# A change to a kernel

A Trainium2 kernel in raw Bass. Each change is traced through the code before it is run; then its result is given, and at the end why.

## The inputs

From the reference program:

~~~python
kernel_name = 'mk_adaln_d1_jaxref_r8_01c4a1'
_drawn_inputs = setup_inputs
def setup_inputs(seed: int=0):
    np.random.seed(seed)
    _w = jnp.asarray
    def _L0_attn_setup():
        import math
        import jax, jax.numpy as jnp
        import numpy as np
        IN_F, OUT_F, HID = (512, 512, 512)
        WINDOW, STRIPES = (6, 3)
        def make_sparse_mask(n_in=IN_F, n_out=OUT_F, window=WINDOW, stripes=STRIPES):
            m = np.zeros((n_in, n_out), dtype=np.float32)
            stride = int(math.sqrt(n_in))
            for k in range(stripes):
                ps = stride * k
                for i in range(0, n_in, window):
                    m[ps + i:ps + i + window, i:i + window] = 1.0
            mb = m.astype(bool)
            return jnp.asarray((mb | mb.T).astype(np.float32))
        key = jax.random.key(seed)
        k1, k2, k3, k4 = jax.random.split(key, 4)
        scale = 1.0 / math.sqrt(IN_F)
        x = jax.random.normal(k1, (8, 96, IN_F), dtype=jnp.float32)
        w1 = jax.random.normal(k2, (HID, IN_F), dtype=jnp.float32) * scale
        w2 = jax.random.normal(k3, (OUT_F, HID), dtype=jnp.float32) * scale
        b2 = jax.random.normal(k4, (OUT_F,), dtype=jnp.float32) * scale
        return {'x': x, 'w1': w1, 'w2': w2, 'b2': b2, 'sparse_mask': make_sparse_mask()}
    _L0_attn_in = _L0_attn_setup()
    def _L0_ffn_setup():
        import jax, jax.numpy as jnp
        import numpy as np
        NUM_EXPERTS = 32
        D_MODEL = 512
        TOP_K = 2
        key = jax.random.key(seed)
        k1, k2, k3, k4 = jax.random.split(key, 4)
        x = jax.random.normal(k1, (2, 256, D_MODEL), dtype=jnp.float32)
        gate_w = jax.random.normal(k2, (NUM_EXPERTS, D_MODEL), dtype=jnp.float32) * 0.02
        expert_w = jax.random.normal(k3, (NUM_EXPERTS, D_MODEL, D_MODEL), dtype=jnp.float32) * 0.02
        expert_b = jax.random.normal(k4, (NUM_EXPERTS, D_MODEL), dtype=jnp.float32) * 0.02
        return {'x': x, 'gate_w': gate_w, 'expert_w': expert_w, 'expert_b': expert_b}
    _L0_ffn_in = _L0_ffn_setup()
    _L0_c = _w((lambda *s: np.random.randn(*s).astype(np.float32) * 0.05)(4, 512))
    _L0_wmod = _w((lambda *s: np.random.randn(*s).astype(np.float32) * 0.05)(512, 6 * 512) * 512 ** (-0.5))
    _d = {'L0_attn_x': _L0_attn_in['x'], 'L0_attn_w1': _L0_attn_in['w1'], 'L0_attn_w2': _L0_attn_in['w2'], 'L0_attn_b2': _L0_attn_in['b2'], 'L0_attn_sparse_mask': _L0_attn_in['sparse_mask'], 'L0_ffn_gate_w': _L0_ffn_in['gate_w'], 'L0_ffn_expert_w': _L0_ffn_in['expert_w'], 'L0_ffn_expert_b': _L0_ffn_in['expert_b'], 'L0_c': _L0_c, 'L0_wmod': _L0_wmod}
    _x0 = _d['L0_attn_x']
    _d['L0_attn_x'] = jax.random.normal(jax.random.fold_in(jax.random.key(seed), 1), (4, 256, 512), dtype=_x0.dtype)
    del _x0
    return _d
def setup_inputs(seed=0):
    import zlib
    import numpy as np
    out = dict(_drawn_inputs(seed))
    spreads = {}
    factors = {'L0_attn_b2': 6.971, 'L0_ffn_expert_b': 8.0}
    for name, (base, spread) in spreads.items():
        noise = np.random.default_rng([zlib.crc32(name.encode()), seed]).standard_normal(out[name].shape)
        drawn = base * np.exp(spread * noise) if base else spread * noise
        out[name] = jnp.asarray(drawn.astype(out[name].dtype))
    for name, factor in factors.items():
        out[name] = (out[name] * factor).astype(out[name].dtype)
    return out
~~~

## The kernel

This version passes the check below. Parts that the changes do not touch are left out, as marked.

~~~python
from contextlib import ExitStack
import concourse.bass as bass
from concourse import mybir
F32 = mybir.dt.float32
F32R = mybir.dt.float32r
I32 = mybir.dt.int32
U32 = mybir.dt.uint32
ALU = mybir.AluOpType
ACT = mybir.ActivationFunctionType
AX_X = mybir.AxisListType.X
P = 128
D = 512
NC = D // P
T = 1024
NT = T // P
NB = 4
PAIR = NT // NB
E = 32
K = 2
NOV = (K * T - 1) // P
NCOL = 48
RING = 8
UNIT = NC * D
FIRST = 8
SPLIT = 2
GA, SB, CB, GB = range(4)
ROW_SA, COL_SA, ROW_CA, COL_CA = range(4)
ROW = {GA: 4, SB: 5, CB: 6, GB: 7}
M_JOBS = 8
Y_RING = 8
AHEAD = 6
EPS = 1e-5
EMPTY = 4096.0
C_ID, C_TRI, C_ONE, C_IOTA = 0, 128, 256, 384
C_UP, C_INC, C_PID = 512, 512 + E + 1, 512 + 2 * E + 1
C_ALL = C_PID + K * NT
def adaln_moe(nc, x, w1, w2t, b2, maskt, gatet, wexp, bexp, ct, wmod, consts, out):
    ctx = ExitStack()
    with ctx:
        def sb(name, shape, dt=F32):
            return ctx.enter_context(nc.sbuf_tensor(name, shape, dt))
        def psum(name, shape):
            return ctx.enter_context(nc.psum_tensor(name, shape, F32))
        def sem(name):
            return ctx.enter_context(nc.semaphore(name))
        h2_rows = nc.dram_tensor("h2_rows", [T, D], F32).ap()
        y_rows = nc.dram_tensor("y_rows", [K * T, D], F32).ap()
        mod_rows = nc.dram_tensor("mod_rows", [4, NB, D], F32).ap()
        raw = sb("raw", [P, RING, UNIT])
        w_hi = sb("w_hi", [P, 2, NC, D], F32R)
        w_lo = sb("w_lo", [P, 2, NC, D], F32R)
# ... lines 52 to 55 left out
        xs = sb("xs", [P, NT, D])
# ... lines 57 to 59 left out
        bc = sb("bc", [P, 4, NB, D])
        g = sb("g", [P, 4, D])
        cst = sb("cst", [P, C_ALL])
        b2_bc = sb("b2_bc", [P, D])
        gate = sb("gate", [P, NC, E])
        c_raw = sb("c_raw", [P, NC, NB])
# ... lines 66 to 71 left out
        mv2 = sb("mv2", [P, NT, 2])
        rstd2 = sb("rstd2", [P, NT])
# ... lines 74 to 78 left out
        before = sb("before", [P, NT + 1, E])
# ... lines 80 to 85 left out
        over_cmp = sb("over_cmp", [E, 16])
        over_expert = sb("over_expert", [1, 16], I32)
        over_count = sb("over_count", [1, 1], I32)
        gather_at = sb("gather_at", [P, NCOL], U32)
        scatter_at = sb("scatter_at", [P, NCOL], U32)
        over_at = sb("over_at", [P, 2], U32)
        mod_tmp = g[0:NB, 2:4, :]
        row_sa, row_ca = bc[0:NB, GB, 2, :], bc[0:NB, GB, 1, :]
        row_of = [bc[0:NB, n, 3, :] for n in range(4)]
        ring_g = [h[:, c, :].bitcast(F32) for h in (attn_hi, attn_lo) for c in range(NC)]
        over_i = act[0:E, 0, 0:2 * P].bitcast(I32).rearrange("p (a m) -> p a m", a=2)
        over = act[0:E, 0, 2 * P:3 * P]
        place_f = act[:, 0, 3 * P:3 * P + 6 * K * NT].rearrange("p (a k n) -> p a k n", a=6, k=K)
# ... lines 99 to 115 left out
        ps_t = psum("ps_t", [P, 4, 512])
        ps_y = psum("ps_y", [P, 2, 512])
        ps_m = psum("ps_m", [P, 2, 512])
        ident = cst[:, C_ID:C_ID + P]
        tri = cst[:, C_TRI:C_TRI + P]
        ones = cst[:, C_ONE:C_ONE + P]
        iota = cst[:, C_IOTA:C_IOTA + P]
        upper = cst[0:E, C_UP:C_UP + E + 1]
        upper_inc = cst[0:E, C_INC:C_INC + E]
        pair_id = cst[:, C_PID:C_PID + K * NT].rearrange("p (k n) -> p k n", k=K)
        consts_landed = sem("consts_landed")
        params_landed = sem("params_landed")
        raw_landed = [sem(f"raw_landed{s}") for s in range(RING)]
        x_landed = [sem(f"x_landed{s}") for s in range(2)]
        mask_landed = sem("mask_landed")
        h2_written = [sem(f"h2_written{s}") for s in range(2)]
        bexp_landed = sem("bexp_landed")
        silu_done = sem("silu_done")
        hi_ready = sem("hi_ready")
        lo_ready = sem("lo_ready")
        m_done = sem("m_done")
        m_read = sem("m_read")
        gains_ready = sem("gains_ready")
        mod_stored = [sem(f"mod_stored{n}") for n in range(4)]
        mod_landed = [sem(f"mod_landed{n}") for n in range(4)]
        col_ready = sem("col_ready")
        attn_done = sem("attn_done")
# ... lines 143 to 159 left out
        h2_ready = sem("h2_ready")
# ... lines 161 to 175 left out
        place_ready = sem("place_ready")
        row_hot_ready = sem("row_hot_ready")
        col_one_ready = sem("col_one_ready")
# ... lines 179 to 205 left out
        ov_turn = sem("ov_turn")
        ov_done = sem("ov_done")
        rows_complete = sem("rows_complete")
        rows_landed = [sem(f"rows_landed{n}") for n in range(NT)]
        second_ready = sem("second_ready")
        sum_ready = sem("sum_ready")
        out_ready = [sem(f"out_ready_{w}") for w in ("pool", "dve")]
        stored = sem("stored")
        dve_chain = sem("dve_chain")
        pool_chain = sem("pool_chain")
        def unit_source(j):
            if j >= 2:
                return wmod.rearrange("(p c) n -> p c n", c=NC)[:, :, (j - 2) * D:(j - 1) * D]
            return (w1, w2t)[j].rearrange("(p c) n -> p c n", c=NC)
        def slot3(s):
            return raw[:, s, :].rearrange("p (c n) -> p c n", c=NC)
        block = ctx.enter_context(nc.Block())
        @block.sync
        def _(sp):
            sp.dma_start(c_raw[:], ct.rearrange("p (c b) -> p c b", c=NC)).then_inc(consts_landed, 16)
            sp.dma_start(cst[:], consts).then_inc(consts_landed, 16)
            def load_unit(j):
                sp.dma_start(slot3(j), unit_source(j)).then_inc(raw_landed[j], 16)
            load_unit(0)
            load_unit(1)
            sp.dma_start(g[:], maskt.rearrange("p (c n) -> p c n", c=NC)).then_inc(mask_landed, 16)
            x_v = x.rearrange("(n p) d -> p n d", p=P)
            for s in range(2):
                n = slice(s * NT // 2, (s + 1) * NT // 2)
                sp.dma_start(xs[:, n, :], x_v[:, n, :]).then_inc(x_landed[s], 16)
            load_unit(2)
            load_unit(3)
            sp.dma_start(b2_bc[:], b2.rearrange("(a n) -> a n", a=1).broadcast_to([P, D])
# ... lines 239 to 242 left out
            def load_expert(e, u):
                sp.dma_start(raw[:, u, :], wexp[bass.ds(e, 1), :, :].rearrange("a p n -> (a p) n")
                             ).then_inc(raw_landed[u], 16)
            def store_h2(n):
                sp.wait_ge(h2_ready, n + 1)
                sp.dma_start(h2_rows[n * P:(n + 1) * P, :], h2[:, n % 2, :]).then_inc(h2_written[n % 2], 16)
            for u in range(SPLIT):
                sp.wait_ge(lo_ready, 2 * u + 2)
                load_expert(u, u)
            def store_mod(n):
                if n in (GA, GB):
                    sp.wait_ge(gains_ready, 1 + (n == GB))
                else:
                    sp.wait_ge(m_read, ROW[n] + 1)
                sp.dma_start(mod_rows[n], row_of[n]).then_inc(mod_stored[n], 16)
            def broadcast(n):
                sp.wait_ge(mod_stored[n], 16)
                sp.dma_start(bc[:, n, :, :].rearrange("p b d -> p (b d)"),
                             mod_rows[n:n + 1].rearrange("a b d -> a (b d)").broadcast_to([P, NB * D])
                             ).then_inc(mod_landed[n], 16)
            def reload(u, job):
                sp.wait_ge(m_done, job + 1)
                load_expert(u, u)
            reload(2, ROW_SA)
# ... lines 267 to 275 left out
            broadcast(CB)
            for n in range(NT // 2):
                store_h2(n)
            reload(7, ROW[GB])
            for n in range(NT // 2, NT):
                store_h2(n)
            store_mod(GB)
            broadcast(GB)
            with sp.Fori(1, E // RING) as i:
                for u in range(RING):
                    sp.wait_ge(lo_ready, i * (2 * RING) + 2 * (SPLIT + u + 1 - RING))
                    load_expert(i * RING + u, u)
            sp.wait_ge(owner_ready, 2)
            count = sp.value_load(over_count[0:1, 0:1], min_val=0, max_val=NOV)
            sp.wait_ge(lo_ready, 2 * (SPLIT + E))
            with sp.If(count > 0):
                with sp.Fori(0, NOV) as q:
# ... lines 293 to 304 left out
            y_v = y_rows.rearrange("(k n p) d -> n p k d", p=P, k=K)
            for n in range(NT):
                sp.dma_start(raw[:, n, 0:K * D].rearrange("p (k d) -> p k d", k=K), y_v[n]
                             ).then_inc(rows_landed[n], 16)
            out_v = out.rearrange("b (a p) d -> (b a) p d", p=P)
            for n in range(NT):
                sp.wait_ge(out_ready[n % 2], n // 2 + 1)
                sp.dma_start(out_v[n], xs[:, n, :]).then_inc(stored, 16)
            sp.wait_ge(stored, 16 * NT)
        @block.scalar
        def _(a):
            s = nc.scalar
            a.wait_ge(consts_landed, 2 * 16)
            s.activation(c_silu[:], c_raw[:], ACT.Silu).then_inc(silu_done, 1)
            def split_hi(u, slot, h):
                c = slice(2 * h, 2 * h + 2)
                s.copy(w_hi[:, u % 2, c, :], slot3(slot)[:, c, :]).then_inc(hi_ready, 1)
            def read_m(job, dst, src):
                a.wait_ge(m_done, job + 1)
                s.copy(dst, src).then_inc(m_read, 1)
            def read_row(job, dst):
                read_m(job, dst, ps_m[0:NB, job % 2, :])
            def read_col(job, n):
                read_m(job, mod_col[:, n, :, :].rearrange("p c b -> p (c b)"), ps_m[:, job % 2, 0:NC * NB])
            def modulate(n):
                a.wait_ge(t_done, n + 1)
                if n == 0:
                    a.wait_ge(col_ready, 1)
                b = n // PAIR
                nt = norm[:, n % 2, :].rearrange("p (c m) -> p c m", c=NC)
                for c in range(NC):
                    s.activation(nt[:, c, :], ps_t[:, n % 2, c * P:(c + 1) * P], ACT.Identity,
                                 bias=mod_col[:, 0, c, b:b + 1], scale=mod_col[:, 1, c, b:b + 1]
                                 ).then_inc(ht_ready, 1)
                if n >= 2:
                    a.wait_ge(y_done, n - 1)
                a.wait_ge(ht_ready, NC * (n + 1))
                s.copy(ht_hi[:, :, (n % 2) * P:(n % 2 + 1) * P], nt).then_inc(ht_hi_done, 1)
            def gelu(n):
                a.wait_ge(y_read, n + 1)
                s.activation(act[:, n % 2, :], act[:, n % 2, :], ACT.Gelu).then_inc(gelu_done, 1)
            def copy_h2t(n):
                a.wait_ge(t2_done, n + 1)
                if n >= 2:
                    a.wait_ge(logits_done, n - 1)
                s.copy(g[:, n % 2, :], ps_t[:, 2 + n % 2, :]).then_inc(h2t_ready, 1)
            def expert_hi(e0, u, h):
                if isinstance(e0, int) and e0 + u < 2:
                    a.wait_ge(attn_done, NC)
                else:
                    a.wait_ge((half_used, expert_done)[h], e0 + u)
                if h == 0:
                    a.wait_ge(raw_landed[u % RING], e0 * 2 + 16 * (2 + u // RING))
                split_hi(u, u % RING, h)
            for u in range(SPLIT):
                a.wait_ge(raw_landed[u], 16)
                split_hi(u, u, 0)
                split_hi(u, u, 1)
            for c in range(NC):
                a.wait_ge(attn_read, c + 1)
                s.copy(attn_hi[:, c, :], h2[:, c % 2, :]).then_inc(attn_hi_done, 1)
            read_row(ROW_SA, row_sa)
            read_col(COL_SA, 0)
            read_row(ROW_CA, row_ca)
            read_col(COL_CA, 1)
            modulate(0)
            modulate(1)
            read_row(ROW[GA], row_of[GA])
            modulate(2)
            gelu(0)
            read_row(ROW[SB], row_of[SB])
            modulate(3)
            gelu(1)
            read_row(ROW[CB], row_of[CB])
            modulate(4)
            gelu(2)
            modulate(5)
            gelu(3)
            modulate(6)
            gelu(4)
            copy_h2t(0)
            modulate(7)
            gelu(5)
            copy_h2t(1)
            expert_hi(0, 0, 0)
            expert_hi(0, 0, 1)
            gelu(6)
            copy_h2t(2)
            gelu(7)
            copy_h2t(3)
            expert_hi(0, 1, 0)
            expert_hi(0, 1, 1)
            read_row(ROW[GB], row_of[GB])
            copy_h2t(4)
            copy_h2t(5)
            copy_h2t(6)
            copy_h2t(7)
            a.wait_ge(x2_ready, NT)
# ... lines 403 to 405 left out
            for h in range(2):
                a.wait_ge(share_t_done, h + 1)
                s.copy(share_t[:, h * 512:(h + 1) * 512], ps_t[0:E, 2 + h, :]).then_inc(share_t_read, 1)
            def rows_hi(e0, u):
                a.wait_ge(g_used, e0 + u + 1)
                a.wait_ge(expert_done, e0 + u)
                k = u % 2
                s.copy(ht_hi[:, :, k * P:(k + 1) * P], ps_t[:, k, :].rearrange("p (c m) -> p c m", c=NC)
                       ).then_inc(xt_hi_done, 1)
            def rows_out(e0, u):
                a.wait_ge(expert_done, e0 + u + 2)
                a.wait_ge(rows_left, e0 + u + 1)
                s.copy(ring_y[u % Y_RING], ps_m[:, u % 2, :]).then_inc(expert_read, 1)
            def pick_share(i, j):
                a.wait_ge(bias_done, i * PAIR + j + 1)
                s.copy(share_now[:, j, :], share_t[:, bass.ds(i * (PAIR * P) + j * P, P)]
                       ).then_inc(share_picked, 1)
            def step(i, u, last=False):
                rows_hi(i * RING, u + 1)
                more = not (last and u >= RING - 2)
                if more:
                    expert_hi(i * RING, u + 2, 0)
                rows_out(i * RING, u)
                if more:
                    expert_hi(i * RING, u + 2, 1)
                if u % 4 == 1:
                    pick_share(i, u // 4)
            a.wait_ge(share_t_read, 2)
            a.wait_ge(g_used, 1)
            s.copy(ht_hi[:, :, 0:P], ps_t[:, 0, :].rearrange("p (c m) -> p c m", c=NC)
                   ).then_inc(xt_hi_done, 1)
            with a.Fori(0, E // RING - 1) as i:
                for u in range(RING):
                    step(i, u)
# ... lines 440 to 442 left out
            with a.If(count > 0):
                with a.Fori(0, NOV) as q:
                    with a.If(count > q):
                        a.wait_ge(ov_w, 16 * q + 16)
                        s.copy(w_hi[:, 0, :, :], slot3(0)).then_inc(ov_hi, 1)
                        a.wait_ge(ov_t, q + 1)
                        s.copy(ht_hi[:, :, 0:P], ps_t[:, 0, :].rearrange("p (c m) -> p c m", c=NC)
                               ).then_inc(ov_hi, 1)
                        a.wait_ge(ov_y, q + 1)
                        s.copy(act[:, 0, :], ps_m[:, 0, :]).then_inc(ov_out, 1)
                    with a.Else():
                        a.nop()
# ... lines 455 to 463 left out
        def _(v):
            d = nc.vector
            linked = [0]
            def link(ins):
                linked[0] += 1
                ins.then_inc(dve_chain, 1)
                v.wait_ge(dve_chain, linked[0])
            def split_lo(j, slot, need):
                for h in range(2):
                    c = slice(2 * h, 2 * h + 2)
                    v.wait_ge(hi_ready, need + h + 1)
                    d.tensor_tensor(w_lo[:, j % 2, c, :], slot3(slot)[:, c, :],
                                    w_hi[:, j % 2, c, :].bitcast(F32), ALU.subtract).then_inc(lo_ready, 1)
            def expert_lo(e0, u):
                split_lo(u, u % RING, e0 * 2 + 2 * (SPLIT + u))
            def norm_stats(m, n, done):
                link(d.bn_stats(stats[:, n, :], xs[:, n, :]))
                d.bn_aggr(m[:, n, :], stats[:, n, :]).then_inc(done, 1)
            def norm_rows(n):
                if n >= 2:
                    v.wait_ge(ht_lo_done, n - 1)
                d.tensor_scalar(norm[:, n % 2, :], xs[:, n, :], mv[:, n, 0:1], rstd[:, n:n + 1],
                                ALU.subtract, ALU.mult).then_inc(norm_ready, 1)
            def mask_attn(c):
                v.wait_ge(attn_done, c + 1)
                if c >= 2:
                    v.wait_ge(attn_lo_done, c - 1)
                d.tensor_tensor(h2[:, c % 2, :], ps_t[:, c, :], g[:, c, :], ALU.mult).then_inc(attn_read, 1)
            def attn_lo_part(c):
                v.wait_ge(attn_hi_done, c + 1)
                d.tensor_tensor(attn_lo[:, c, :], h2[:, c % 2, :], attn_hi[:, c, :].bitcast(F32),
                                ALU.subtract).then_inc(attn_lo_done, 1)
            def ht_lo_part(n):
                v.wait_ge(ht_hi_done, n + 1)
                m = slice((n % 2) * P, (n % 2 + 1) * P)
                d.tensor_tensor(ht_lo[:, :, m], norm[:, n % 2, :].rearrange("p (c m) -> p c m", c=NC),
                                ht_hi[:, :, m].bitcast(F32), ALU.subtract).then_inc(ht_lo_done, 1)
            def add_b2(n):
                v.wait_ge(y_done, n + 1)
                if n >= 2:
                    v.wait_ge(x2_ready, n - 1)
                d.tensor_tensor(act[:, n % 2, :], ps_y[:, n % 2, :], b2_bc[:], ALU.add).then_inc(y_read, 1)
            def bound_gain(n, turn):
                v.wait_ge(m_read, ROW[n] + 1)
                row = row_of[n]
                link(d.tensor_scalar(mod_tmp[:, 0, :], row, 0.0, 2.0, ALU.is_ge, ALU.mult))
                link(d.tensor_scalar(mod_tmp[:, 0, :], mod_tmp[:, 0, :], -1.0, None, ALU.add))
                link(d.scalar_tensor_tensor(out=mod_tmp[:, 1, :], in0=row, scalar=-1.0, in1=row,
                                            op0=ALU.mult, op1=ALU.max))
                d.scalar_tensor_tensor(out=row, in0=mod_tmp[:, 1, :], scalar=0.25, in1=mod_tmp[:, 0, :],
                                       op0=ALU.max, op1=ALU.mult).then_inc(gains_ready, 1)
                v.wait_ge(gains_ready, turn + 1)
            def second_stats(n):
                v.wait_ge(x2_ready, n + 1)
                norm_stats(mv2, n, stats2_done)
            def scale_rows(n):
                v.wait_ge(rstd2_done, n + 1)
                b, row = n // PAIR, h2[:, n % 2, :]
                if n < 2:
                    v.wait_ge(attn_lo_done, NC)
                    v.wait_ge(mod_landed[SB], 16)
                    v.wait_ge(mod_landed[CB], 16)
                else:
                    v.wait_ge(t2_done, n - 1)
                    v.wait_ge(h2_written[n % 2], 16 * (n // 2))
                link(d.tensor_scalar(row, xs[:, n, :], mv2[:, n, 0:1], rstd2[:, n:n + 1],
                                     ALU.subtract, ALU.mult))
                link(d.scalar_tensor_tensor(out=row, in0=bc[:, CB, b, :], scalar=1.0, in1=row,
                                            op0=ALU.add, op1=ALU.mult))
                d.tensor_tensor(row, row, bc[:, SB, b, :], ALU.add).then_inc(h2_ready, 1)
            def pick(n):
                v.wait_ge(logits_done, n + 1)
                link(d.max(top[:, n, :], ps_t[:, 2 + n % 2, 0:E]))
                d.max_index(top_at[:, n % 2, :], top[:, n, :], ps_t[:, 2 + n % 2, 0:E]).then_inc(logits_read, 1)
            def pick_hot(b):
                n = slice(PAIR * b, PAIR * (b + 1))
                v.wait_ge(logits_read, PAIR * (b + 1))
                link(d.tensor_copy(top_e[:, :, n].rearrange("p k n -> p n k"), top_at[:, :, 0:K]))
                link(d.tensor_tensor(hot[:, :, n, :],
                                     iota[:, 0:E].unsqueeze(1).unsqueeze(1).broadcast_to([P, K, PAIR, E]),
                                     top_e[:, :, n].unsqueeze(3).broadcast_to([P, K, PAIR, E]), ALU.is_equal))
                link(d.tensor_tensor(prod[:, n, :], hot[:, 0, n, :], hot[:, 1, n, :], ALU.add))
                for m in range(PAIR * b, PAIR * (b + 1)):
                    d.tensor_tensor(before[:, m + 1, :], before[:, m, :], prod[:, m, :], ALU.add
                                    ).then_inc(picks_ready, 1)
                    v.wait_ge(picks_ready, m + 1)
            link(d.memset(before[:, 0, :], 0.0))
            split_lo(0, 0, 0)
            split_lo(1, 1, 2)
            for n in range(NT):
                if n % (NT // 2) == 0:
                    v.wait_ge(x_landed[n // (NT // 2)], 16)
                norm_stats(mv, n, stats_done)
            v.wait_ge(rstd_done, 1)
            norm_rows(0)
# ... lines 559 to 567 left out
            attn_lo_part(3)
            v.wait_ge(m_read, COL_CA + 1)
            d.tensor_scalar(mod_col[:, 1, :, :], mod_col[:, 1, :, :], 1.0, None, ALU.add
                            ).then_inc(col_ready, 1)
# ... lines 572 to 576 left out
            bound_gain(GA, 0)
            v.wait_ge(params_landed, 2 * 16)
            add_b2(0)
            ht_lo_part(2)
            norm_rows(4)
            add_b2(1)
            ht_lo_part(3)
            norm_rows(5)
            add_b2(2)
            ht_lo_part(4)
            norm_rows(6)
            second_stats(0)
            add_b2(3)
# ... lines 590 to 602 left out
            add_b2(6)
            second_stats(4)
            pick(1)
            scale_rows(3)
            add_b2(7)
            pick_hot(0)
            expert_lo(0, 0)
            second_stats(5)
            pick(2)
            scale_rows(4)
            bound_gain(GB, 1)
            second_stats(6)
            pick(3)
            scale_rows(5)
            pick_hot(1)
            expert_lo(0, 1)
            second_stats(7)
            pick(4)
            scale_rows(6)
            pick(5)
            scale_rows(7)
            pick_hot(2)
            pick(6)
            pick(7)
            pick_hot(3)
            d.tensor_tensor(w_tmp[:, 0, :], top[:, :, 1], top[:, :, 0], ALU.subtract).then_inc(exp_in, 1)
            v.wait_ge(total_done, 1)
            link(d.tensor_scalar(over_i[:, 0, :], ps_m[0:E, 0, 0:P], float(P - 1), None, ALU.add))
            link(d.tensor_scalar(over_i[:, 1, :], over_i[:, 0, :], 7, None, ALU.arith_shift_right))
            d.tensor_scalar(over[:], over_i[:, 1, :], -1.0, 0.0, ALU.add, ALU.max).then_inc(over_ready, 1)
            v.wait_ge(exp_done, 1)
            link(d.tensor_scalar(w_tmp[:, 2, :], w_tmp[:, 1, :], 1.0, None, ALU.add))
# ... lines 635 to 649 left out
            BOTH, RANK, OVER, LANE = range(4)
# ... lines 651 to 663 left out
            link(d.tensor_tensor(f_sum, f_sum, f_is, ALU.mult))
            d.tensor_tensor(f_col, f_sum, top_e[:], ALU.add).then_inc(place_ready, 1)
            v.wait_ge(place_ready, 1)
            d.tensor_tensor(col_one[:], iota[:, 0:NCOL].unsqueeze(1).broadcast_to([P, K * NT, NCOL]),
                            place_f[:, 4].rearrange("p k n -> p (k n)").unsqueeze(2).broadcast_to(
                                [P, K * NT, NCOL]), ALU.is_equal).then_inc(col_one_ready, 1)
            for k in range(K):
                d.tensor_tensor(row_hot[k],
                                iota.unsqueeze(1).broadcast_to([P, NT, P]),
                                place_f[:, 2, k, :].unsqueeze(2).broadcast_to([P, NT, P]), ALU.is_equal
                                ).then_inc(row_hot_ready, 1)
            v.wait_ge(table_done, 1)
            link(d.tensor_scalar(slot_f[:, 0, :], ps_t[:, 0, 0:NCOL], 0.0, EMPTY, ALU.is_equal, ALU.mult))
            link(d.scalar_tensor_tensor(out=slot_f[:, 1, :], in0=ps_t[:, 0, 0:NCOL], scalar=-1.0,
                                        in1=slot_f[:, 0, :], op0=ALU.add, op1=ALU.add))
            link(d.tensor_scalar(slot_f[:, 2, :], slot_f[:, 1, :], float(T), -float(T), ALU.is_ge,
                                 ALU.mult))
            d.tensor_tensor(gather_at[:], slot_f[:, 1, :], slot_f[:, 2, :], ALU.add).then_inc(slots_ready, 1)
            d.tensor_copy(scatter_at[:], slot_f[:, 1, :]).then_inc(slots_ready, 1)
            link(d.tensor_scalar(over_cmp[:], iota[0:E, 0:16], over_end[:, 0:1], None, ALU.is_ge))
            d.tensor_copy(over_count[:], over_base[0:1, E:E + 1]).then_inc(owner_ready, 1)
            v.wait_ge(owner_done, 1)
            d.tensor_scalar(over_expert[:], ps_y[0:1, 0, 0:16], float(E - 1), None, ALU.min
                            ).then_inc(owner_ready, 1)
            def rows_lo(e0, u):
                v.wait_ge(xt_hi_done, e0 + u + 1)
                k = u % 2
                d.tensor_tensor(ht_lo[:, :, k * P:(k + 1) * P],
                                ps_t[:, k, :].rearrange("p (c m) -> p c m", c=NC),
                                ht_hi[:, :, k * P:(k + 1) * P].bitcast(F32), ALU.subtract
                                ).then_inc(xt_lo_done, 1)
# ... lines 695 to 698 left out
            def bias(i, j):
                v.wait_ge(bias_done, i * PAIR + PAIR + j + 1)
                v.wait_ge(bias_added, i * PAIR + j + 1)
                d.tensor_tensor(h2[:, j, :], ps_y[:, j, :], bc[:, GB, bass.ds(i, 1), :].rearrange(
                    "p a d -> p (a d)"), ALU.mult).then_inc(bias_scaled, 1)
            def step(i, u, last=False):
                rows_lo(i * RING, u + 1)
                if not (last and u >= RING - 2):
                    expert_lo(i * RING, u + 2)
                if u % 4 == 3:
                    bias(i, u // 4)
# ... lines 710 to 715 left out
            with v.If(count > 0):
                with v.Fori(0, NOV) as q:
                    with v.If(count > q):
                        v.wait_ge(ov_hi, 2 * q + 1)
                        d.tensor_tensor(w_lo[:, 0, :, :], slot3(0), w_hi[:, 0, :, :].bitcast(F32),
                                        ALU.subtract).then_inc(ov_lo, 1)
                        v.wait_ge(ov_hi, 2 * q + 2)
                        d.tensor_tensor(ht_lo[:, :, 0:P], ps_t[:, 0, :].rearrange("p (c m) -> p c m", c=NC),
                                        ht_hi[:, :, 0:P].bitcast(F32), ALU.subtract).then_inc(ov_lo, 1)
                    with v.Else():
                        v.nop()
# ... lines 727 to 731 left out
            for n in range(NT):
                v.wait_ge(rows_landed[n], 16)
                v.wait_ge(second_ready, n + 1)
                row = raw[:, n, 0:D]
                link(d.scalar_tensor_tensor(out=row, in0=row, scalar=weight[:, 0, n:n + 1],
                                            in1=raw[:, n, D:2 * D], op0=ALU.mult, op1=ALU.add))
                if n % 2 == 0:
                    d.tensor_tensor(row, row, bc[:, GB, n // PAIR, :], ALU.mult).then_inc(sum_ready, 1)
                else:
                    link(d.tensor_tensor(row, row, bc[:, GB, n // PAIR, :], ALU.mult))
                    d.tensor_tensor(xs[:, n, :], xs[:, n, :], row, ALU.add).then_inc(out_ready[1], 1)
        @block.gpsimd
        def _(p):
            q7 = nc.gpsimd
            p.sem_inc(half_used, 1)
            p.sem_inc(expert_done, 1)
            p.sem_inc(expert_read, 2)
# ... lines 749 to 752 left out
            p.sem_inc(bias_added, PAIR)
            q7.memset(half[:], -0.5).then_inc(half_done, 1)
            p.wait_ge(half_done, 1)
            chained = [0]
            def link(ins):
                chained[0] += 1
                ins.then_inc(pool_chain, 1)
                p.wait_ge(pool_chain, chained[0])
            def power(m, out_, n0, n1, done):
                link(q7.tensor_scalar(out_[:, n0:n1], m[:, n0:n1, 1], EPS, None, ALU.add))
                q7.tensor_tensor(out_[:, n0:n1], out_[:, n0:n1], half[:, n0:n1], ALU.pow).then_inc(done, 1)
# ... lines 764 to 767 left out
            def add_attn(n):
                p.wait_ge(gelu_done, n + 1)
                if n == 0:
                    p.wait_ge(mod_landed[GA], 16)
                row = act[:, n % 2, :]
                link(q7.tensor_tensor(row, row, bc[:, GA, n // PAIR, :], ALU.mult))
                q7.tensor_tensor(xs[:, n, :], xs[:, n, :], row, ALU.add).then_inc(x2_ready, 1)
            def second_rstd(n):
                p.wait_ge(stats2_done, n + 1)
                power(mv2, rstd2, n, n + 1, rstd2_done)
# ... lines 778 to 790 left out
            def gather(at, s, done):
                q7.indirect_dma_start(ring_g[s], None, h2_rows, bass.IndirectOffsetOnAxis(ap=at, axis=0),
                                      bounds_check=T - 1, oob_is_err=False).then_inc(done, 16)
            def scatter(at, rows, done):
                q7.indirect_dma_start(y_rows, bass.IndirectOffsetOnAxis(ap=at, axis=0), rows, None,
                                      bounds_check=K * T - 1, oob_is_err=False).then_inc(done, 16)
# ... lines 797 to 824 left out
            with p.If(count > 0):
                with p.Fori(0, NOV) as q:
                    with p.If(count > q):
                        q7.tensor_copy(over_at[:, 0:1], gather_at[:, bass.ds(q + E, 1)]).then_inc(ov_at, 1)
                        q7.tensor_copy(over_at[:, 1:2], scatter_at[:, bass.ds(q + E, 1)]).then_inc(ov_at, 1)
                        p.wait_ge(ov_at, 2 * q + 2)
                        p.sem_inc(ov_turn, 1)
# ... lines 832 to 838 left out
                        p.nop()
                    p.nop()
                p.nop()
            with p.Else():
                p.nop()
            p.sem_inc(rows_complete, 1)
            for n in range(0, NT, 2):
                p.wait_ge(sum_ready, n // 2 + 1)
                q7.tensor_tensor(xs[:, n, :], xs[:, n, :], raw[:, n, 0:D], ALU.add).then_inc(out_ready[0], 1)
        @block.tensor
        def _(pe):
            t_ = nc.tensor
            def product(out_, l_hi, l_lo, r_hi, r_lo, chunks=range(NC)):
                for c in chunks:
                    t_.matmul(out_, l_hi(c), r_hi(c), start=(c == 0), stop=False)
                    t_.matmul(out_, l_hi(c), r_lo(c), start=False, stop=False)
                    ins = t_.matmul(out_, l_lo(c), r_hi(c), start=False, stop=(c == NC - 1))
                return ins
            def mod_row(slot, job):
                pe.wait_ge(raw_landed[slot], 16)
                if job >= 2:
                    pe.wait_ge(m_read, job - 1)
                for c in range(NC):
                    ins = t_.matmul(ps_m[0:NB, job % 2, :], c_silu[:, c, :], slot3(slot)[:, c, :],
                                    start=(c == 0), stop=(c == NC - 1))
                ins.then_inc(m_done, 1)
            def mod_columns(row, job):
                pe.wait_ge(m_read, job)
                for c in range(NC):
                    ins = t_.transpose(ps_m[:, job % 2, c * NB:(c + 1) * NB], row[:, c * P:(c + 1) * P],
                                       ident[0:NB, 0:NB])
                ins.then_inc(m_done, 1)
            def transposes(n):
                pe.wait_ge(norm_ready, n + 1)
                if n < 2:
                    pe.wait_ge(attn_read, n + 1)
                else:
                    pe.wait_ge(ht_ready, NC * (n - 1))
                for c in range(NC):
                    ins = t_.transpose(ps_t[:, n % 2, c * P:(c + 1) * P], norm[:, n % 2, c * P:(c + 1) * P],
                                       ident)
                ins.then_inc(t_done, 1)
            def attention(n):
                pe.wait_ge(ht_lo_done, n + 1)
                if n == 0:
                    pe.wait_ge(attn_lo_done, NC)
                if n >= 2:
                    pe.wait_ge(y_read, n - 1)
                m = slice((n % 2) * P, (n % 2 + 1) * P)
                product(ps_y[:, n % 2, :], lambda c: ht_hi[:, c, m], lambda c: ht_lo[:, c, m],
                        lambda c: attn_hi[:, c, :], lambda c: attn_lo[:, c, :]).then_inc(y_done, 1)
            def transposes2(n):
                pe.wait_ge(h2_ready, n + 1)
                if n < 2:
                    pe.wait_ge(attn_read, NC)
                else:
                    pe.wait_ge(logits_read, n - 1)
                for c in range(NC):
                    ins = t_.transpose(ps_t[:, 2 + n % 2, c * P:(c + 1) * P], h2[:, n % 2, c * P:(c + 1) * P],
                                       ident)
                ins.then_inc(t2_done, 1)
            def logits(n):
                pe.wait_ge(h2t_ready, n + 1)
                for c in range(NC):
                    ins = t_.matmul(ps_t[:, 2 + n % 2, 0:E], g[:, n % 2, c * P:(c + 1) * P], gate[:, c, :],
                                    start=(c == 0), stop=(c == NC - 1))
                ins.then_inc(logits_done, 1)
            def ranks(n0, n1):
                pe.wait_ge(picks_ready, n1)
                o = ps_m[:, 1, n0 * E:n1 * E]
                t_.matmul(o, tri, prod[:, n0:n1, :].rearrange("p n e -> p (n e)"), start=True, stop=False)
                t_.matmul(o, ones, before[:, n0:n1, :].rearrange("p n e -> p (n e)"), start=False, stop=True
                          ).then_inc(ranks_done, n1 - n0)
            pe.wait_ge(lo_ready, 2 * SPLIT)
            for c in range(NC):
                m = slice(c * P, (c + 1) * P)
                product(ps_t[:, c, :], lambda q: w_hi[:, 0, q, m], lambda q: w_lo[:, 0, q, m],
                        lambda q: w_hi[:, 1, q, :], lambda q: w_lo[:, 1, q, :]).then_inc(attn_done, 1)
            pe.wait_ge(silu_done, 1)
            mod_row(2, ROW_SA)
            mod_columns(row_sa, COL_SA)
            transposes(0)
            mod_row(3, ROW_CA)
            mod_columns(row_ca, COL_CA)
            transposes(1)
            mod_row(4, ROW[GA])
# ... lines 925 to 983 left out
            def transpose_rows(e0, u):
                pe.wait_ge(gathered[u % 8], e0 * 2 + 16 * (u // 8 + 1))
                for c in range(NC):
                    ins = t_.transpose(ps_t[:, u % 2, c * P:(c + 1) * P],
                                       ring_g[u % 8][:, c * P:(c + 1) * P], ident)
                ins.then_inc(g_used, 1)
# ... lines 990 to 994 left out
            def bias(i, j):
                pe.wait_ge(share_picked, i * PAIR + j + 1)
                pe.wait_ge(bias_scaled, i * PAIR + j + 1)
                t_.matmul(ps_y[:, j, :], share_now[:, j, :], b_exp,
                          start=True, stop=True).then_inc(bias_done, 1)
# ... lines 1000 to 1047 left out
def kernel(L0_attn_x, L0_attn_w1, L0_attn_w2, L0_attn_b2, L0_attn_sparse_mask, L0_ffn_gate_w,
# ... lines 1049 to 1052 left out
    def chunked(a):
        return np.ascontiguousarray(a.reshape(NC, P, -1).transpose(1, 0, 2).reshape(P, -1))
# ... lines 1055 to 1072 left out
    args = [nc.dram_tensor(n, v.shape, mybir.dt.from_np(v.dtype), kind="ExternalInput").ap()
            for n, v in arrays.items()]
    out = nc.dram_tensor("out_0", (NB, PAIR * P, D), F32, kind="ExternalOutput").ap()
# ... lines 1076 to 1079 left out
~~~

## The check

Each version is built for the chip and then run in the instruction-level simulator with its race detector on. The run must end, and the outputs must be finite and agree with the reference within bounds. A version can fail by a data race, a semaphore race, a deadlock, NaN or inf, wrong values, a read of memory that it has not written, or a refusal by the build. The simulator fills memory that was never written with NaN and refuses most reads of bytes that still belong to an earlier tile. The race detector takes semaphore waits and drains, with what follows from them, as order. Queue order serves between TensorE's matmuls and transposes, except in the row-tile case below; on another engine it does not order a compute instruction's write after an earlier compute instruction's read, whatever the distance. It also counts as data races, when nothing orders them, two engines on one PSUM bank and 32-partition quadrant, reads included; two matmuls from different row tiles of one tiling mode into one bank and quadrant; and two Pool instructions in which different Q7 cores both read or both write the same 16 partitions, the cores being counted from each operand's start partition. A wait on an engine's compute instruction covers its earlier compute instructions. Most reads of SBUF or PSUM bytes last written under another tensor's name are refused, padding included.

## Change 1, to the kernel above

~~~diff
--- before.py
+++ after.py
@@ -89,7 +89,7 @@
         gather_at = sb("gather_at", [P, NCOL], U32)
         scatter_at = sb("scatter_at", [P, NCOL], U32)
         over_at = sb("over_at", [P, 2], U32)
-        mod_tmp = g[0:NB, 2:4, :]
+        mod_tmp = act[0:NB, :, :]
         row_sa, row_ca = bc[0:NB, GB, 2, :], bc[0:NB, GB, 1, :]
         row_of = [bc[0:NB, n, 3, :] for n in range(4)]
         ring_g = [h[:, c, :].bitcast(F32) for h in (attn_hi, attn_lo) for c in range(NC)]
@@ -123,9 +123,11 @@
         upper = cst[0:E, C_UP:C_UP + E + 1]
         upper_inc = cst[0:E, C_INC:C_INC + E]
         pair_id = cst[:, C_PID:C_PID + K * NT].rearrange("p (k n) -> p k n", k=K)
+        c_landed = sem("c_landed")
         consts_landed = sem("consts_landed")
         params_landed = sem("params_landed")
         raw_landed = [sem(f"raw_landed{s}") for s in range(RING)]
+        half_landed = [sem(f"half_landed{j}") for j in range(SPLIT)]
         x_landed = [sem(f"x_landed{s}") for s in range(2)]
         mask_landed = sem("mask_landed")
         h2_written = [sem(f"h2_written{s}") for s in range(2)]
@@ -209,7 +211,8 @@
         rows_landed = [sem(f"rows_landed{n}") for n in range(NT)]
         second_ready = sem("second_ready")
         sum_ready = sem("sum_ready")
-        out_ready = [sem(f"out_ready_{w}") for w in ("pool", "dve")]
+        out_ready = sem("out_ready")
+        last_ready = sem("last_ready")
         stored = sem("stored")
         dve_chain = sem("dve_chain")
         pool_chain = sem("pool_chain")
@@ -222,13 +225,16 @@
         block = ctx.enter_context(nc.Block())
         @block.sync
         def _(sp):
-            sp.dma_start(c_raw[:], ct.rearrange("p (c b) -> p c b", c=NC)).then_inc(consts_landed, 16)
-            sp.dma_start(cst[:], consts).then_inc(consts_landed, 16)
+            sp.dma_start(c_raw[:], ct.rearrange("p (c b) -> p c b", c=NC)).then_inc(c_landed, 16)
             def load_unit(j):
                 sp.dma_start(slot3(j), unit_source(j)).then_inc(raw_landed[j], 16)
-            load_unit(0)
-            load_unit(1)
+            for h in range(2):
+                for j in range(SPLIT):
+                    c = slice(2 * h, 2 * h + 2)
+                    sp.dma_start(slot3(j)[:, c, :], unit_source(j)[:, c, :]
+                                 ).then_inc((half_landed, raw_landed)[h][j], 16)
             sp.dma_start(g[:], maskt.rearrange("p (c n) -> p c n", c=NC)).then_inc(mask_landed, 16)
+            sp.dma_start(cst[:], consts).then_inc(consts_landed, 16)
             x_v = x.rearrange("(n p) d -> p n d", p=P)
             for s in range(2):
                 n = slice(s * NT // 2, (s + 1) * NT // 2)
@@ -247,11 +253,11 @@
                 sp.wait_ge(h2_ready, n + 1)
                 sp.dma_start(h2_rows[n * P:(n + 1) * P, :], h2[:, n % 2, :]).then_inc(h2_written[n % 2], 16)
             for u in range(SPLIT):
-                sp.wait_ge(lo_ready, 2 * u + 2)
+                sp.wait_ge(lo_ready, 2 * SPLIT)
                 load_expert(u, u)
             def store_mod(n):
-                if n in (GA, GB):
-                    sp.wait_ge(gains_ready, 1 + (n == GB))
+                if n == GA:
+                    sp.wait_ge(gains_ready, 1)
                 else:
                     sp.wait_ge(m_read, ROW[n] + 1)
                 sp.dma_start(mod_rows[n], row_of[n]).then_inc(mod_stored[n], 16)
@@ -279,8 +285,6 @@
             reload(7, ROW[GB])
             for n in range(NT // 2, NT):
                 store_h2(n)
-            store_mod(GB)
-            broadcast(GB)
             with sp.Fori(1, E // RING) as i:
                 for u in range(RING):
                     sp.wait_ge(lo_ready, i * (2 * RING) + 2 * (SPLIT + u + 1 - RING))
@@ -308,13 +312,16 @@
                              ).then_inc(rows_landed[n], 16)
             out_v = out.rearrange("b (a p) d -> (b a) p d", p=P)
             for n in range(NT):
-                sp.wait_ge(out_ready[n % 2], n // 2 + 1)
+                if n < NT - 1:
+                    sp.wait_ge(out_ready, n + 1)
+                else:
+                    sp.wait_ge(last_ready, 1)
                 sp.dma_start(out_v[n], xs[:, n, :]).then_inc(stored, 16)
             sp.wait_ge(stored, 16 * NT)
         @block.scalar
         def _(a):
             s = nc.scalar
-            a.wait_ge(consts_landed, 2 * 16)
+            a.wait_ge(c_landed, 16)
             s.activation(c_silu[:], c_raw[:], ACT.Silu).then_inc(silu_done, 1)
             def split_hi(u, slot, h):
                 c = slice(2 * h, 2 * h + 2)
@@ -324,6 +331,9 @@
                 s.copy(dst, src).then_inc(m_read, 1)
             def read_row(job, dst):
                 read_m(job, dst, ps_m[0:NB, job % 2, :])
+            def read_row_cb():
+                a.wait_ge(m_done, ROW[CB] + 1)
+                s.activation(row_of[CB], ps_m[0:NB, ROW[CB] % 2, :], ACT.Copy, bias=1.0).then_inc(m_read, 1)
             def read_col(job, n):
                 read_m(job, mod_col[:, n, :, :].rearrange("p c b -> p (c b)"), ps_m[:, job % 2, 0:NC * NB])
             def modulate(n):
@@ -356,10 +366,10 @@
                 if h == 0:
                     a.wait_ge(raw_landed[u % RING], e0 * 2 + 16 * (2 + u // RING))
                 split_hi(u, u % RING, h)
-            for u in range(SPLIT):
-                a.wait_ge(raw_landed[u], 16)
-                split_hi(u, u, 0)
-                split_hi(u, u, 1)
+            for h in range(2):
+                for j in range(SPLIT):
+                    a.wait_ge((half_landed, raw_landed)[h][j], 16)
+                    split_hi(j, j, h)
             for c in range(NC):
                 a.wait_ge(attn_read, c + 1)
                 s.copy(attn_hi[:, c, :], h2[:, c % 2, :]).then_inc(attn_hi_done, 1)
@@ -373,9 +383,12 @@
             modulate(2)
             gelu(0)
             read_row(ROW[SB], row_of[SB])
+            for u in range(2):
+                for h in range(2):
+                    expert_hi(0, u, h)
             modulate(3)
             gelu(1)
-            read_row(ROW[CB], row_of[CB])
+            read_row_cb()
             modulate(4)
             gelu(2)
             modulate(5)
@@ -386,14 +399,10 @@
             modulate(7)
             gelu(5)
             copy_h2t(1)
-            expert_hi(0, 0, 0)
-            expert_hi(0, 0, 1)
             gelu(6)
             copy_h2t(2)
             gelu(7)
             copy_h2t(3)
-            expert_hi(0, 1, 0)
-            expert_hi(0, 1, 1)
             read_row(ROW[GB], row_of[GB])
             copy_h2t(4)
             copy_h2t(5)
@@ -430,6 +439,12 @@
                     expert_hi(i * RING, u + 2, 1)
                 if u % 4 == 1:
                     pick_share(i, u // 4)
+            a.wait_ge(gains_ready, 2)
+            a.dma_start(mod_rows[GB], row_of[GB]).then_inc(mod_stored[GB], 16)
+            a.wait_ge(mod_stored[GB], 16)
+            a.dma_start(bc[:, GB, :, :].rearrange("p b d -> p (b d)"),
+                        mod_rows[GB:GB + 1].rearrange("a b d -> a (b d)").broadcast_to([P, NB * D])
+                        ).then_inc(mod_landed[GB], 16)
             a.wait_ge(share_t_read, 2)
             a.wait_ge(g_used, 1)
             s.copy(ht_hi[:, :, 0:P], ps_t[:, 0, :].rearrange("p (c m) -> p c m", c=NC)
@@ -468,14 +483,14 @@
                 linked[0] += 1
                 ins.then_inc(dve_chain, 1)
                 v.wait_ge(dve_chain, linked[0])
-            def split_lo(j, slot, need):
+            def split_lo(j, slot, h, before):
+                c = slice(2 * h, 2 * h + 2)
+                v.wait_ge(hi_ready, before + 1)
+                d.tensor_tensor(w_lo[:, j % 2, c, :], slot3(slot)[:, c, :],
+                                w_hi[:, j % 2, c, :].bitcast(F32), ALU.subtract).then_inc(lo_ready, 1)
+            def expert_lo(e0, u):
                 for h in range(2):
-                    c = slice(2 * h, 2 * h + 2)
-                    v.wait_ge(hi_ready, need + h + 1)
-                    d.tensor_tensor(w_lo[:, j % 2, c, :], slot3(slot)[:, c, :],
-                                    w_hi[:, j % 2, c, :].bitcast(F32), ALU.subtract).then_inc(lo_ready, 1)
-            def expert_lo(e0, u):
-                split_lo(u, u % RING, e0 * 2 + 2 * (SPLIT + u))
+                    split_lo(u, u % RING, h, e0 * 2 + 2 * (SPLIT + u) + h)
             def norm_stats(m, n, done):
                 link(d.bn_stats(stats[:, n, :], xs[:, n, :]))
                 d.bn_aggr(m[:, n, :], stats[:, n, :]).then_inc(done, 1)
@@ -526,11 +541,10 @@
                 else:
                     v.wait_ge(t2_done, n - 1)
                     v.wait_ge(h2_written[n % 2], 16 * (n // 2))
-                link(d.tensor_scalar(row, xs[:, n, :], mv2[:, n, 0:1], rstd2[:, n:n + 1],
-                                     ALU.subtract, ALU.mult))
-                link(d.scalar_tensor_tensor(out=row, in0=bc[:, CB, b, :], scalar=1.0, in1=row,
-                                            op0=ALU.add, op1=ALU.mult))
-                d.tensor_tensor(row, row, bc[:, SB, b, :], ALU.add).then_inc(h2_ready, 1)
+                link(d.scalar_tensor_tensor(out=row, in0=xs[:, n, :], scalar=mv2[:, n, 0:1],
+                                            in1=bc[:, CB, b, :], op0=ALU.subtract, op1=ALU.mult))
+                d.scalar_tensor_tensor(out=row, in0=row, scalar=rstd2[:, n:n + 1], in1=bc[:, SB, b, :],
+                                       op0=ALU.mult, op1=ALU.add).then_inc(h2_ready, 1)
             def pick(n):
                 v.wait_ge(logits_done, n + 1)
                 link(d.max(top[:, n, :], ps_t[:, 2 + n % 2, 0:E]))
@@ -548,8 +562,9 @@
                                     ).then_inc(picks_ready, 1)
                     v.wait_ge(picks_ready, m + 1)
             link(d.memset(before[:, 0, :], 0.0))
-            split_lo(0, 0, 0)
-            split_lo(1, 1, 2)
+            for h in range(2):
+                for j in range(SPLIT):
+                    split_lo(j, j, h, 2 * h + j)
             for n in range(NT):
                 if n % (NT // 2) == 0:
                     v.wait_ge(x_landed[n // (NT // 2)], 16)
@@ -580,6 +595,8 @@
             ht_lo_part(2)
             norm_rows(4)
             add_b2(1)
+            expert_lo(0, 0)
+            expert_lo(0, 1)
             ht_lo_part(3)
             norm_rows(5)
             add_b2(2)
@@ -606,16 +623,13 @@
             scale_rows(3)
             add_b2(7)
             pick_hot(0)
-            expert_lo(0, 0)
             second_stats(5)
             pick(2)
             scale_rows(4)
-            bound_gain(GB, 1)
             second_stats(6)
             pick(3)
             scale_rows(5)
             pick_hot(1)
-            expert_lo(0, 1)
             second_stats(7)
             pick(4)
             scale_rows(6)
@@ -672,6 +686,7 @@
                                 iota.unsqueeze(1).broadcast_to([P, NT, P]),
                                 place_f[:, 2, k, :].unsqueeze(2).broadcast_to([P, NT, P]), ALU.is_equal
                                 ).then_inc(row_hot_ready, 1)
+            bound_gain(GB, 1)
             v.wait_ge(table_done, 1)
             link(d.tensor_scalar(slot_f[:, 0, :], ps_t[:, 0, 0:NCOL], 0.0, EMPTY, ALU.is_equal, ALU.mult))
             link(d.scalar_tensor_tensor(out=slot_f[:, 1, :], in0=ps_t[:, 0, 0:NCOL], scalar=-1.0,
@@ -735,11 +750,11 @@
                 row = raw[:, n, 0:D]
                 link(d.scalar_tensor_tensor(out=row, in0=row, scalar=weight[:, 0, n:n + 1],
                                             in1=raw[:, n, D:2 * D], op0=ALU.mult, op1=ALU.add))
-                if n % 2 == 0:
+                if n < NT - 1:
                     d.tensor_tensor(row, row, bc[:, GB, n // PAIR, :], ALU.mult).then_inc(sum_ready, 1)
                 else:
                     link(d.tensor_tensor(row, row, bc[:, GB, n // PAIR, :], ALU.mult))
-                    d.tensor_tensor(xs[:, n, :], xs[:, n, :], row, ALU.add).then_inc(out_ready[1], 1)
+                    d.tensor_tensor(xs[:, n, :], xs[:, n, :], row, ALU.add).then_inc(last_ready, 1)
         @block.gpsimd
         def _(p):
             q7 = nc.gpsimd
@@ -842,9 +857,9 @@
             with p.Else():
                 p.nop()
             p.sem_inc(rows_complete, 1)
-            for n in range(0, NT, 2):
-                p.wait_ge(sum_ready, n // 2 + 1)
-                q7.tensor_tensor(xs[:, n, :], xs[:, n, :], raw[:, n, 0:D], ALU.add).then_inc(out_ready[0], 1)
+            for n in range(NT - 1):
+                p.wait_ge(sum_ready, n + 1)
+                q7.tensor_tensor(xs[:, n, :], xs[:, n, :], raw[:, n, 0:D], ALU.add).then_inc(out_ready, 1)
         @block.tensor
         def _(pe):
             t_ = nc.tensor
@@ -909,12 +924,17 @@
                 t_.matmul(o, tri, prod[:, n0:n1, :].rearrange("p n e -> p (n e)"), start=True, stop=False)
                 t_.matmul(o, ones, before[:, n0:n1, :].rearrange("p n e -> p (n e)"), start=False, stop=True
                           ).then_inc(ranks_done, n1 - n0)
-            pe.wait_ge(lo_ready, 2 * SPLIT)
-            for c in range(NC):
-                m = slice(c * P, (c + 1) * P)
-                product(ps_t[:, c, :], lambda q: w_hi[:, 0, q, m], lambda q: w_lo[:, 0, q, m],
-                        lambda q: w_hi[:, 1, q, :], lambda q: w_lo[:, 1, q, :]).then_inc(attn_done, 1)
+            for h in range(2):
+                pe.wait_ge(lo_ready, SPLIT * (h + 1))
+                for c in range(NC):
+                    m = slice(c * P, (c + 1) * P)
+                    ins = product(ps_t[:, c, :], lambda q: w_hi[:, 0, q, m], lambda q: w_lo[:, 0, q, m],
+                                  lambda q: w_hi[:, 1, q, :], lambda q: w_lo[:, 1, q, :],
+                                  range(2 * h, 2 * h + 2))
+                    if h == 1:
+                        ins.then_inc(attn_done, 1)
             pe.wait_ge(silu_done, 1)
+            pe.wait_ge(consts_landed, 16)
             mod_row(2, ROW_SA)
             mod_columns(row_sa, COL_SA)
             transposes(0)
~~~

### Trace

1. Hunks in order.
 - `mod_tmp` moves from `g[0:NB, 2:4, :]` to `act[0:NB, :, :]`.
 - New semaphores `c_landed`, `half_landed[2]`, `last_ready`; `out_ready` becomes one semaphore.
 - SP: `c_raw` signals `c_landed`; units 0 and 1 load in halves; `cst` loads after the mask; the first expert loads wait for `lo_ready` 4; `store_mod(GB)` and `broadcast(GB)` leave; the output waits change.
 - ACT: waits on `c_landed`; halves are split in a new order; `read_row_cb` adds 1.0; `expert_hi(0, 0..1)` moves up; ACT issues the GB store and broadcast.
 - DVE: `split_lo` works per half; `scale_rows` is two ops; `expert_lo(0, 0..1)` moves after `add_b2(1)`; `bound_gain(GB, 1)` moves after the `row_hot` loop; the tail changes.
 - Pool: adds seven output rows.
 - PE: attention weights are formed in two half passes over `ps_t` banks 0 to 3, then a `consts_landed` wait.

2. First loads. SP issues (h0,j0), (h0,j1), (h1,j0), (h1,j1). `half_landed[j]` and `raw_landed[j]` each get 16 from one DMA, so no two in-flight DMAs share a semaphore. ACT waits in the same order and raises `hi_ready` 1 to 4. DVE waits `before + 1` with `2 * h + j`: 1, 2, 3, 4. These agree.

3. Could an expert load overwrite a slot still being read? SP now waits for `lo_ready` 4, which covers both halves of both units. `lo_ready` follows `hi_ready`, which follows both landings. The load is ordered.

4. PE passes. h=0 waits for `lo_ready` 2, meaning chunks 0 and 1 of both units; h=1 waits for 4. Each `c` uses its own bank `ps_t[:, c, :]`, with `start` only at chunk 0 and `stop` at chunk 3. Four groups are open at once, but in four different banks, so no `first_mm` clears another group's bits (the Trainium skill, "PSUM — Partial Sum Buffer", limits the clear to one bank and the written quadrants). `attn_done` reaches 4 in pass h=1 only. The lambdas are called inside `product`, while `m` holds the current value.

5. Constants. PE waits for `consts_landed` 16 before `mod_columns` and `transposes` read `ident`. The one DMA left on that semaphore gives exactly 16. DVE's printed uses of `iota` come in `pick_hot`, behind `logits_done`, which PE raises after that wait.

6. Moved `expert_hi(0, u, h)`. For u=0 it waits for `attn_done` 4 and `raw_landed[0]` at 0+16*2 = 32, reached by the second half load plus the expert load. It writes `w_hi`; PE's reads are covered by `attn_done` and DVE's by the expert load's `lo_ready` 4. `expert_lo(0,0)` waits for `hi_ready` 5 and 6, `expert_lo(0,1)` for 7 and 8. The `w_lo` writes come after `mask_attn(3)` waited for `attn_done` 4.

7. Does that move close a wait cycle? DVE stops in `expert_lo(0,0)` until ACT passes `gelu(0)` and `read_row(ROW[SB])`. `gelu(0)` needs `y_read` 1, given by the earlier `add_b2(0)`. The old `ht_lo_part(3)` already needed ACT's `modulate(3)`, which sits after the same SB read. The expert loads need only `lo_ready` 4. No cycle appears.

8. `scale_rows`. CB now holds 1 + cb: the `ACT.Copy` with bias 1.0 is the only writer of that row before `store_mod(CB)`, which waits for `m_read` 7. The first op gives (x - mean)(1 + cb) and is linked; the second multiplies by `rstd2` and adds SB. This is the same formula with different rounding.

9. GB transfer. ACT waits for `gains_ready` 2, stores, waits for 16, then broadcasts. DVE raises it after waits satisfied by ACT work placed earlier: softmax inputs and the printed copies. The broadcast overwrites `row_of[GB]` only after its store has landed. Part of the softmax code is left out.

10. Output tail. `sum_ready` is raised for n=0..6, Pool waits n+1 and raises `out_ready` to 7; SP waits 1..7 and then `last_ready` 1. All counts match.

11. `mod_tmp` for GA. `bound_gain(GA, 0)` writes `act[0:4, 0:2, :]`, and the next write of `act` in `add_b2(0)` comes after `v.wait_ge(gains_ready, turn + 1)`. With turn 0 that waits for 1 and is ordered.

12. `mod_tmp` for GB. What else lives in `act` then? `over_i = act[0:E, 0, 0:2 * P]`, `over` at columns 256 to 383, and `place_f = act[:, 0, 3 * P:3 * P + 6 * K * NT]`, which is columns 384 to 479 on all partitions. The first op of `bound_gain` writes `mod_tmp[:, 0, :]`, which is partitions 0 to 3, columns 0 to 511 of `act` slot 0. It covers all of `place_f` on those partitions.

13. Who reads `place_f` just before? The loop `d.tensor_tensor(row_hot[k], ..., place_f[:, 2, k, :]...)`: for k=0 columns 384+32 to 423, for k=1 columns 424 to 431. `col_one` also reads `place_f[:, 4]`, columns 448 to 463. The next DVE instruction of substance is the write of `mod_tmp[:, 0, :]`.

14. Is anything waited for in between? The last wait before the reads is `v.wait_ge(place_ready, 1)`, which covers only earlier instructions. The reads raise `col_one_ready` and `row_hot_ready`, and DVE waits for neither. `bound_gain` opens with `v.wait_ge(m_read, ROW[GB] + 1)`, i.e. 8, raised by ACT's earlier `read_row(ROW[GB], ...)`, which does not follow `row_hot`. The later `link` waits come after the write is issued. The `table_done` wait, which follows the PE's use of the hot tables, now stands after `bound_gain`.

15. Can DVE queue order serve? The check says it does not order a write after an earlier read. The passing code guards such pairs: `mask_attn` waits for `attn_lo_done` before rewriting `h2`. The k=1 read and the `mod_tmp` write are therefore unordered on partitions 0 to 3, columns 424 to 431. With the old home in `g` there was no such overlap.

16. Forecast. The semaphore counts and arithmetic close, and no deadlock shows. The unordered write of `act[0:4, 0, :]` after the `row_hot` reads of `place_f` is in straight-line code, present on every schedule. A data race is the expected first failure.

Verdict before the run: it fails with a data race (chance of passing: 6 in 100).

### Result

The version failed with a data race.

~~~text
RaceCondition: Single-core race (core 0)
WRITE(act) without proper synchronization with prior op READ(act) which is DVE instruction #155, but this WRITE is only synchronized with DVE instructions through #154.
Prior Instruction I-1053 : DVE TensorTensor wait:S[place_ready]>=1 out=[dt.float32@g_set+1024:[[2048, 128], [1, 768]]] in=[dt.float32@cst_set+384:[[593, 128], [0, 16], [1, 48]], dt.float32@act_set+448:[[1024, 128], [1, 16], [0, 48]]] op=AluOpType.is_equal  update:S[col_one_ready]++1
Current Instruction I-1057 : DVE TensorScalarPtr wait:S[m_read]>=8 out=[dt.float32@act_set:[[1024, 4], [1, 512]]] in=[dt.float32@bc_set+7680:[[8192, 4], [1, 512]], 0, 2] op0=AluOpType.is_ge reverse0=False op1=AluOpType.mult reverse1=False apply_transpose=False is_tensor_scalar_addr=False is_scalar_tensor_tensor=False is_tensor_tensor_scan=False negate_second_output=False  update:S[dve_chain]++1
~~~

## Trying a fix

Steps 12 to 15 found this fault. I-1057 is the first write of `bound_gain(GB, 1)` to `mod_tmp`; I-1053 is the `col_one` read of `place_f` at `act_set+448`, DVE #155, while the write's order reaches only #154. `bound_gain(GB, 1)` belongs behind `table_done`, which follows the hot tables' use.

~~~diff
--- before.py
+++ after.py
@@ -687,6 +687,6 @@
                                 place_f[:, 2, k, :].unsqueeze(2).broadcast_to([P, NT, P]), ALU.is_equal
                                 ).then_inc(row_hot_ready, 1)
+            v.wait_ge(table_done, 1)
             bound_gain(GB, 1)
-            v.wait_ge(table_done, 1)
             link(d.tensor_scalar(slot_f[:, 0, :], ps_t[:, 0, 0:NCOL], 0.0, EMPTY, ALU.is_equal, ALU.mult))
             link(d.scalar_tensor_tensor(out=slot_f[:, 1, :], in0=ps_t[:, 0, 0:NCOL], scalar=-1.0,
~~~

The PE can form the table only after `col_one` and both `row_hot` tables exist, so `table_done` should order their reads of `place_f`, and earlier PE reads of `over`, before the write. No count changes. The risk is that the left-out PE work before `table_done` needs ACT work behind the `gains_ready` wait, which would deadlock; the printed ACT work there concerns gathered rows, which come after the table. Another fault hidden by this one remains possible. Chance of passing: 80 in 100.

The patched version passed the check.

The pass confirms that the race is gone; speed was not timed and the patched version was not run on a chip. That `table_done` follows both hot tables' reads rests on left-out PE lines, a guess the run bears out. It adds more order than the `place_f` reads need: a wait for `row_hot_ready` to reach 2 would cover all three, since a wait on an engine's compute instruction covers its earlier compute instructions. The patch also gives up the overlap of `bound_gain(GB, 1)` with PE's table. "the printed ACT work there concerns gathered rows" is false: `expert_hi` and `pick_share` stand there too.

## Why change 1 failed

The deciding rule comes from the stated check: outside TensorE, queue order does not order a compute instruction's write after an earlier compute instruction's read. In the passing kernel the call stood before `place_f` was filled, and `mod_tmp` lay in `g`. Harm on a chip is unclear: the VectorE page puts the last input consumed before the drain, but also says an instruction that is not held starts earlier.

The trace in hindsight. The forecast was right. Steps 12 to 15 decided it. Step 15 singles out the k=1 read at 424 to 431; the message reports first the `col_one` read at 448 to 463, which step 13 had listed. Step 15's last sentence holds of `place_f` alone: the message puts the output of `col_one` at `g_set+1024`, which is where the old `mod_tmp` begins, so the moved call would have overwritten that table had the scratch stayed in `g`.
Step 5 is false in "DVE's printed uses of `iota` come in `pick_hot`": `col_one`, `row_hot` and `over_cmp` use it too, all later, so its ordering conclusion stands.
Step 6 leans on a `mask_attn(3)` call that is in left-out lines, and step 9 on left-out softmax code. The patched version's pass shows that the GB transfer and the new half-unit order end cleanly under the checker.

To carry over. When scratch is moved to an alias of another buffer and its user is moved later, list every view of that buffer still being read, or yet to be read, there, and require a wait or an explicit drain that covers each reader's completion before the first scratch write, even on the same VectorE queue.
